# A change to a kernel

A Trainium2 kernel in raw Bass for eight cores. Each change is traced through the code before it is run; then its result is given, and at the end why.

## The inputs

From the reference program:

~~~python
kernel_name = 'mk_conv_seq_d4_conv_nchw512_r2_236206'
~~~

The reference program's inputs, by name, type and shape, before any split over the cores:

~~~text
x: float32 [8, 256, 32, 32]
L0_conv_gn_w: float32 [256]
L0_conv_gn_b: float32 [256]
L0_conv_wq: float32 [256, 256]
L0_conv_bq: float32 [256]
L0_conv_wk: float32 [256, 256]
L0_conv_bk: float32 [256]
L0_conv_wv: float32 [256, 256]
L0_conv_bv: float32 [256]
L0_conv_wp: float32 [256, 256]
L0_conv_bp: float32 [256]
L1_conv_gn_gamma: float32 [256]
L1_conv_gn_beta: float32 [256]
L1_conv_wq: float32 [256, 256]
L1_conv_bq: float32 [256]
L1_conv_wk: float32 [256, 256]
L1_conv_bk: float32 [256]
L1_conv_wv: float32 [256, 256]
L1_conv_bv: float32 [256]
L1_conv_wp: float32 [256, 256]
L1_conv_bp: float32 [256]
L2_conv_Wq: float32 [32, 256]
L2_conv_bq: float32 [32]
L2_conv_Wk: float32 [32, 256]
L2_conv_bk: float32 [32]
L2_conv_Wv: float32 [256, 256]
L2_conv_bv: float32 [256]
L2_conv_gamma: float32 [1]
L3_conv_w_proj: float32 [256, 768]
L3_conv_b_proj: float32 [768]
L3_conv_w_out: float32 [256, 256]
L3_conv_b_out: float32 [256]
~~~

## The kernel

This version passes the check below. Parts that the changes do not touch are left out, as marked.

~~~python
from contextlib import ExitStack
import concourse.bass as bass
from concourse import mybir
F32 = mybir.dt.float32
F32R = mybir.dt.float32r
ALU = mybir.AluOpType
ACT = mybir.ActivationFunctionType
AX_X = mybir.AxisListType.X
CORES = 8
P = 128
C = 256
CT = C // P
N = 1024
NT = N // P
CH = 512
NCH = N // CH
TCH = CH // P
GROUPS = 32
GN_EPS = 1e-6
D = 32
H = 8
HG = P // D
NG = H // HG
ST = 3 * D
SCALE_C = float(C) ** -0.5
SCALE_D = float(D) ** -0.5
DMA = 16
VW = C + 2
BLK = NG * NCH
# ... lines 30 to 32 left out
PAIRS = HG * TCH
SINGLES = NCH * PAIRS
STEP_MAX = SINGLES // NT
LEAD = 4
MAX_FIRST = 4
PV_BANK, DEN_BANK, MAX_BANK = 3, 4, 5
MAX_BANKS = 3
SUM_AT = 4
DIVIDE_AT = 3
DIVIDE_PARTS = 4
ROWS_AT = 4
PROJ_AT = 7
STACKS = [("q", 0, (0,)), ("k", 0, (0,)), ("k", 0, (1,)), ("q", 0, (1,)), ("k", 1, (0, 1)), ("q", 1, (0, 1))]
POOL_STACK = 3
POOL_HEADS = 2
LAG = (2, 2, 3)
SMALL = {}
# ... lines 50 to 56 left out
NS = _at
def build(nc, x, consts, small_dram, w_gn, w2, w3, out):
    ctx = ExitStack()
    with ctx:
        def sb(name, shape, dt=F32):
            return ctx.enter_context(nc.sbuf_tensor(name, shape, dt))
        def sem(name):
            return ctx.enter_context(nc.semaphore(name))
        def sems(name, n):
            return [sem(f"{name}{i}") for i in range(n)]
        banks = ctx.enter_context(nc.psum_tensor("banks", [P, 8, CH], F32))
# ... lines 68 to 72 left out
        PB = 3
# ... lines 74 to 76 left out
        raw = sb("raw", [P, 2, 4, CT, C])
# ... lines 78 to 83 left out
        raw_v2, raw_qk2 = raw2[:, 0:CT * C], raw2[:, CT * C:]
        gamma_wv = raw23[:, RAW3 + RAW2:]
        v_w2 = [sb(f"v_w2_{s}", [P, CT, C], F32R) for s in ("hi", "lo")]
        qk_w2 = [sb(f"qk_w2_{s}", [P, 2, CT, ST], F32R) for s in ("hi", "lo")]
        w_qkv3 = [sb(f"w_qkv3_{s}", [P, 3, CT, C], F32R) for s in ("hi", "lo")]
        out_w = sb("out_w", [P, CT, C])
        small = sb("small", [P, NS])
        ident_mean = sb("ident_mean", [P, 2, P])
        ident, gmean = ident_mean[:, 0, :], ident_mean[:, 1, :]
        ones = sb("ones", [P, D])
        bq_wide = sb("bq_wide", [P, 2, CT, P])
        u_b = sb("u_b", [P, 2, CT])
        o_b = sb("o_b", [P, 3, CT])
        t_b = sb("t_b", [P, 2])
        out_b = sb("out_b", [P, CT])
        def col(l, name):
            at, width = SMALL[l, name]
            return small[:, at:at + width]
        stats = sb("stats", [P, CT, NCH, 6])
        mv = sb("mv", [P, CT, 2])
        gm, dm, vv, ve = (sb(n, [P, CT]) for n in ("gm", "dm", "vv", "ve"))
        neg_half = sb("neg_half", [P, CT])
        neg_one = sb("neg_one", [P, 1])
        neg_scale = sb("neg_scale", [P, 1])
        rstd, gn_s, gn_t = (sb(n, [P, CT]) for n in ("rstd", "gn_s", "gn_t"))
        t_row, row_max, full_max, bias, den, rden = (sb(n, [P, NT]) for n in ("t_row", "row_max", "full_max", "bias", "den", "rden"))
        stacks = [[turned[:, g, 1 - part].rearrange("p (c h) n -> p c h n", c=NCH) for part in range(2)] for g in range(NG)]
        split_at = [a[:, t, :] for a in (u_hi, u_lo) for t in range(CT)]
        split_at += [v.rearrange("p (a j) c -> p a (j c)", a=2)[:, a, :] for v in (v_hi, v_lo) for a in range(2)]
        qk3 = [[(split_at[4 * g + 2 * part], split_at[4 * g + 2 * part + 1]) for part in range(2)] for g in range(NG)]
# ... lines 114 to 124 left out
        consts_loaded, small_loaded, x_loaded = sem("consts_loaded"), sem("small_loaded"), sems("x_loaded", CT)
        wqk_loaded, wvp_loaded, w2_loaded, w3_loaded, out_w_loaded = sems("wqk_loaded", 2), sems("wvp_loaded", 2), sem("w2_loaded"), sem("w3_loaded"), sem("out_w_loaded")
        ones_set, set_for_pool, bq_wide_set = sem("ones_set"), sem("set_for_pool"), sem("bq_wide_set")
        uw_made, vw_made, u_bias_made = (sems(n, 2) for n in ("uw_made", "vw_made", "u_bias_made"))
        uw_hi_done, uw_lo_done, vw_hi_done, vw_lo_done = (sems(n, 2) for n in ("uw_hi_done", "uw_lo_done", "vw_hi_done", "vw_lo_done"))
        u_bias_done, o_bias_made, o_bias_done = (sems(n, 2) for n in ("u_bias_done", "o_bias_made", "o_bias_done"))
        out_b_made, out_b_done = sem("out_b_made"), sem("out_b_done")
        gamma_done, ob2_done = sem("gamma_done"), sem("ob2_done")
        w2_hi, w2_lo, w3_hi, w3_lo = sem("w2_hi"), sem("w2_lo"), sem("w3_hi"), sem("w3_lo")
        chain = sem("chain")
        stats_made = sem("stats_made")
        mv_made, gmean_made, gvar_in, gvar_made, ve_made, rstd_made, norm_made = (
            sems(n, 2) for n in ("mv_made", "gmean_made", "gvar_in", "gvar_made", "ve_made", "rstd_made", "norm_made"))
        h_made = sems("h_made", 2)
        hi_done, lo_done = sems("hi_done", 4), sems("lo_done", 4)
        u_made, u_hi_done, u_lo_done = sems("u_made", 3), sems("u_hi_done", 3), sems("u_lo_done", 3)
        v_made, v_hi_done, v_lo_done, t_made = sems("v_made", 3), sems("v_hi_done", 3), sems("v_lo_done", 3), sems("t_made", 2)
        s_made, bias_set, exp_done, rden_done, p_done = (sems(n, 3) for n in ("s_made", "bias_set", "exp_done", "rden_done", "p_done"))
        turn_made, turned_hi, turned_lo = sems("turn_made", 3), sems("turned_hi", 3), sems("turned_lo", 3)
        acc_made, x_new = sems("acc_made", 3), sems("x_new", 3)
        unit_made, unit_hi, unit_full, unit_lo = sem("unit_made"), sem("unit_hi"), sem("unit_full"), sem("unit_lo")
        stacked, pool_stacked, ones_placed = sems("stacked", len(STACKS)), sem("pool_stacked"), sem("ones_placed")
# ... lines 147 to 151 left out
        inverted, heads_div, proj_made, out_done, stored = (sem(n) for n in ("inverted", "heads_div", "proj_made", "out_done", "stored"))
        def tile(t):
            return slice(t * P, (t + 1) * P)
        def chunk(ch):
            return slice(ch * CH, (ch + 1) * CH)
        def pair(first):
            return banks[:, first:first + 2, :].rearrange("p a n -> p (a n)")
        def value_banks(j2):
            return 4 + 2 * (j2 % 2)
        def turned_half(part, it, half):
            return turned[:, it // TCH, part, half * TCH:(half + 1) * TCH, tile(it % TCH)]
        def turn_bank(half):
            return banks[:, 4 + half, :].rearrange("p (j n) -> p j n", n=P)
        def halves_turned(it, half):
            return NCH * it + half + 1
        VW_BANK = 4
        BIAS_BANK, BIAS = 6, 8
        O_BIAS_BANK = 7
        UNITS = [("q", 0, 0), ("k", 0, 0), ("v", 0, 0), ("v", 0, 1), ("k", 0, 1), ("q", 0, 1),
                 ("q", 1, 0), ("k", 1, 0), ("v", 0, 2), ("v", 0, 3), ("k", 1, 1), ("q", 1, 1)]
        UNIT_BANKS = (0, 1, 6, 7)
        BESIDE = 2
        LATE = 1
        FIRST_BANK = 2
        START3 = [("unit", 2), ("unit", 3), ("unit", 4), ("unit", 5), ("first", 0), ("unit", 6), ("first", 1), ("unit", 7), ("first", 2),
                  ("unit", 8), ("first", 3), ("unit", 9), ("unit", 10)]
        def unit_bank(n):
            return banks[:, UNIT_BANKS[n % len(UNIT_BANKS)], :]
        def qk_before(n):
            return sum(kind != "v" for kind, _, _ in UNITS[:n])
        def unit_whole(k):
            return probs3[PB3 - 1][:, k % HG, :]
        def stack_of(kind, g, ch):
            n = [k == kind and of == g and ch in chunks for k, of, chunks in STACKS].index(True)
            return stacked[n], 3 * DMA * (HG - POOL_HEADS if n == POOL_STACK else HG)
        def unit_index(kind, g, ch):
            return UNITS.index((kind, g, ch))
        RING = []
# ... lines 190 to 193 left out
        def ring(*use):
            n = RING.index(use)
            return n, banks[:, RING_BANK[n], :]
        def ring_before(use):
            return max((n + 1 for n in range(use) if RING_BANK[n] == RING_BANK[use]), default=0)
        def maxima_before(s):
            return min(MAX_FIRST + (STEP_MAX + 2) * s, STEP_MAX * (s + LEAD), (BLK - 1) * SINGLES)
        def maxima_by(s):
            return range(maxima_before(s), maxima_before(s + 1))
        WIDE_FROM = min(s for s in range(STEPS3) if maxima_before(s) == (BLK - 1) * SINGLES) + 1
        four_from = RING.index(("score", WIDE_FROM, 0))
        RING_BANK = [n % RING3 if n < four_from else (MAX_BANK, 0, 1, 2)[(n - four_from) % 4] for n in range(len(RING))]
        def max_bank(c):
            return banks[:, MAX_BANK + c % MAX_BANKS, :]
        def row_bank(n):
            return (ring("rows", n, 0)[1] if n else banks[:, PV_BANK, :])[0:PAIRS, 0:P]
        def proj_bank(t):
            return banks[:, MAX_BANK + 1 + t, :]
        def rows_turned(n):
            return (ring3_full, ring("rows", n, 0)[0] + 1) if n else (rows_made, 1)
        def rows_copied(n):
            return (ring3_free, ring("rows", n, 0)[0] + 1) if n else (rows_done, 1)
        def sum_pairs(s):
            return range((s - SUM_AT) // 2, (s - SUM_AT) // 2 + 1) if s >= SUM_AT and s % 2 == 0 else range(0)
        def stack(eng, n, of_group, done):
            kind, g, chunks = STACKS[n]
            part = "qk".index(kind)
            lo_row, at = (2, 1)[part], slice(chunks[0] * CH, (chunks[-1] + 1) * CH)
            eng.wait_ge(unit_lo, qk_before(unit_index(kind, g, chunks[-1]) + 1))
            for hd in of_group:
                for r in range(3):
                    src = qk3[g][part][r == lo_row][D * hd:D * (hd + 1), at]
                    dst = stacks[g][part][D * r:D * (r + 1), chunks[0]:chunks[-1] + 1, hd, :]
                    src = src.rearrange("p (c n) -> p c n", n=CH)
                    eng.dma_start(dst.bitcast(F32), src.bitcast(F32)).then_inc(done, DMA)
        block = ctx.enter_context(nc.Block())
        @block.sync
        def _(sp):
            sp.dma_start(raw[:, 0, 0:2], w_gn[0][:, 0:2]).then_inc(wqk_loaded[0], DMA)
            sp.dma_start(xa[:, 1, :], x[:, 1, :]).then_inc(x_loaded[1], DMA)
            sp.dma_start(raw[:, 0, 2:4], w_gn[0][:, 2:4]).then_inc(wvp_loaded[0], DMA)
            sp.dma_start(raw[:, 1, 0:2], w_gn[1][:, 0:2]).then_inc(wqk_loaded[1], DMA)
            sp.dma_start(raw[:, 1, 2:4], w_gn[1][:, 2:4]).then_inc(wvp_loaded[1], DMA)
            sp.dma_start(raw2, w2).then_inc(w2_loaded, DMA)
            sp.dma_start(raw3, w3[:, 0:3]).then_inc(w3_loaded, DMA)
            sp.dma_start(out_w[:, :, :], w3[:, 3]).then_inc(out_w_loaded, DMA)
            def place_rows(n):
                sp.wait_ge(*rows_copied(n))
                dst = stacks[n // NCH][0][ST:ST + 1, n % NCH, :, :].rearrange("p h (t q) -> p (h t) q", q=P)
                sp.dma_start(dst.bitcast(F32), max_rows[n % 2].bitcast(F32)).then_inc(rows_placed[n], DMA)
            for n in range(POOL_STACK):
                stack(sp, n, range(HG), stacked[n])
            stack(sp, POOL_STACK, range(POOL_HEADS, HG), stacked[POOL_STACK])
            place_rows(0)
            for n in range(POOL_STACK + 1, len(STACKS)):
                stack(sp, n, range(HG), stacked[n])
            for n in range(1, BLK):
                place_rows(n)
            for ch in range(NCH):
                for t in range(CT):
                    sp.wait_ge(out_done, CT * ch + t + 1)
                    sp.dma_start(out[:, t, chunk(ch)], xa[:, t, chunk(ch)]).then_inc(stored, DMA)
            sp.wait_ge(stored, DMA * NCH * CT)
        @block.tensor
        def _(pe):
            mm = nc.tensor.matmul
            def mm3(dst, lhs, rhs, first, last):
                for n, (i, j) in enumerate(((0, 0), (0, 1), (1, 0))):
                    ins = mm(dst, lhs[i], rhs[j], start=first and n == 0, stop=last and n == 2)
                return ins
            def halves(both, *at):
                return [b[at] for b in both]
            full = slice(0, P)
            h_both, u_both, v_both = (h_hi, h_lo), (u_hi, u_lo), (v_hi, v_lo)
            def make_u_weights(l):
                pe.wait_ge(wqk_loaded[l], DMA)
                if l:
                    pe.wait_ge(exp_done[l - 1], NT)
                for t in range(CT):
                    for m in range(CT):
                        ins = mm(banks[:, 0, t * C:(t + 1) * C], raw[:, l, 0, m, tile(t)], raw[:, l, 1, m, :], start=m == 0, stop=m == CT - 1)
                ins.then_inc(uw_made[l], 1)
            def make_v_weights(l, t):
                if t == 0:
                    pe.wait_ge(wvp_loaded[l], DMA)
                for m in range(CT):
                    mm(banks[:, VW_BANK + t, 0:C], raw[:, l, 2, m, tile(t)], raw[:, l, 3, m, :], start=m == 0, stop=m == CT - 1)
            def make_v_weights_bias(l, t):
                for m in range(CT):
                    ins = mm(banks[:, VW_BANK + t, C:VW], raw[:, l, 0, m, tile(t)], col(l, "bk")[:, m:m + 1].to_broadcast([P, VW - C]), start=m == 0, stop=m == CT - 1)
                ins.then_inc(vw_made[l], 1)
            def make_u_bias(l):
                pe.wait_ge(bq_wide_set, l + 1)
                for t in range(CT):
                    for m in range(CT):
                        mm(banks[:, BIAS_BANK, BIAS + t:BIAS + t + 1], raw[:, l, 1, m, tile(t)], col(l, "bq")[:, m:m + 1], start=m == 0, stop=m == CT - 1)
                for m in range(CT):
                    ins = mm(banks[:, BIAS_BANK, BIAS + CT:BIAS + CT + 1], bq_wide[:, l, m, :], col(l, "bk")[:, m:m + 1], start=m == 0, stop=m == CT - 1)
                ins.then_inc(u_bias_made[l], 1)
            def make_o_bias(l):
                pe.wait_ge(v_lo_done[l], 4)
                for t in range(CT):
                    for m in range(CT):
                        ins = mm(banks[:, O_BIAS_BANK, t:t + 1], raw[:, l, 3, m, tile(t)], col(l, "bv")[:, m:m + 1], start=m == 0, stop=m == CT - 1)
                ins.then_inc(o_bias_made[l], 1)
            def make_out_bias():
                pe.wait_ge(out_w_loaded, DMA)
                pe.wait_ge(v_lo_done[2], 1)
                for t in range(CT):
                    for g in range(NG):
                        ins = mm(banks[:, VW_BANK, t:t + 1], out_w[:, g, tile(t)], col(3, "b")[:, 2 * NG + g:2 * NG + g + 1], start=g == 0, stop=g == NG - 1)
                ins.then_inc(out_b_made, 1)
            def group_mean(l):
                pe.wait_ge(mv_made[l], CT)
                mm(banks[:, 6, 0:CT], gmean, mv[:, :, 0], start=True, stop=True).then_inc(gmean_made[l], 1)
            def group_variance(l):
                pe.wait_ge(gvar_in[l], 1)
                mm(banks[:, 7, 0:CT], gmean, vv[:, :], start=True, stop=True).then_inc(gvar_made[l], 1)
            def convolve_u(l, k):
                which, ch = k % 2, k // 2
                if k == 0:
                    if l < 2:
                        pe.wait_ge(uw_lo_done[l], 1)
                    else:
                        pe.wait_ge(w2_lo, 2)
                        pe.wait_ge(exp_done[l - 1], NT)
                if l < 2:
                    for t in range(CT):
                        pe.wait_ge(hi_done[l], CT * ch + t + 1)
                        for i in range(2):
                            mm(banks[:, k, :], u_w[i][:, t, tile(which)], h_hi[:, t, chunk(ch)], start=t == 0 and i == 0, stop=False)
                    for t in range(CT):
                        pe.wait_ge(lo_done[l], CT * ch + t + 1)
                        ins = mm(banks[:, k, :], u_w[0][:, t, tile(which)], h_lo[:, t, chunk(ch)], start=False, stop=t == CT - 1)
                else:
                    for t in range(CT):
                        pe.wait_ge(lo_done[l], CT * ch + t + 1)
                        ins = mm3(banks[0:ST, k, :], halves(qk_w2, full, which, t), halves(h_both, full, t, chunk(ch)), t == 0, t == CT - 1)
                ins.then_inc(u_made[l], 1)
            def convolve_values(l, j2):
# ... lines 334 to 337 left out
                if j2 == 1 and l:
                    pe.wait_ge(x_new[l - 1], CT * NCH)
                if j2 == 1 and l < 2:
                    pe.wait_ge(u_bias_done[l], 1)
# ... lines 342 to 364 left out
            def turn(l, it):
                pe.wait_ge(p_done[l], it + 1)
                for half in range(NCH):
                    if it == 0:
                        pe.wait_ge(v_lo_done[l], 3)
                    else:
                        pe.wait_ge(turned_lo[l], halves_turned(it - 1, half))
                    for j in range(TCH):
                        ins = nc.tensor.transpose(turn_bank(half)[:, j, :], probs[:, it % PB, tile(half * TCH + j)], ident)
                    ins.then_inc(turn_made[l], 1)
# ... lines 375 to 389 left out
            def attend(l):
                all_keys, early, late = range(NT), range(NT // 2), range(NT // 2, NT)
                if l < 2:
                    for k in range(4):
                        convolve_u(l, k)
                        if l == 0 and k < CT:
                            make_v_weights(0, k)
                            make_v_weights_bias(0, k)
                    convolve_values(l, 0)
                    convolve_values(l, 1)
                else:
                    convolve_u(l, 0)
                    convolve_u(l, 1)
                    convolve_values(l, 0)
                    convolve_values(l, 1)
                    convolve_u(l, 2)
                    convolve_u(l, 3)
                    make_out_bias()
                scores(l, 0)
                scores(l, 1)
                convolve_values(l, 2)
                convolve_values(l, 3)
                for it in range(2, NT):
                    scores(l, it)
                    if l < 2 and it == 2:
                        make_o_bias(l)
                    if it >= LAG[l]:
                        turn(l, it - LAG[l])
                if l < 2:
                    weigh(l, 0, 0, all_keys)
                    turn(l, NT - 2)
                else:
                    weigh(l, 0, 0, early)
                    turn(l, NT - 3)
                    weigh(l, 0, 0, late)
                    turn(l, NT - 2)
                weigh(l, 0, 1, early)
                turn(l, NT - 1)
                weigh(l, 0, 1, late)
                if l < 2:
                    weigh(l, 1, 0, all_keys)
                    weigh(l, 1, 1, all_keys)
            make_u_weights(0)
            pe.wait_ge(consts_loaded, DMA)
            pe.wait_ge(small_loaded, DMA)
            group_mean(0)
            group_variance(0)
            make_u_bias(0)
            attend(0)
            make_u_weights(1)
            group_mean(1)
            make_v_weights(1, 0)
            group_variance(1)
            make_v_weights(1, 1)
            for t in range(CT):
                make_v_weights_bias(1, t)
            make_u_bias(1)
            attend(1)
            attend(2)
            def convolve3(n):
                kind, g, at = UNITS[n]
                dst = unit_bank(n)
                pe.wait_ge(lo_done[3], CT * ((at if kind != "v" else at // 2) + 1))
                if n == 0:
                    pe.wait_ge(w3_lo, 3)
                if BESIDE <= n < 2 * BESIDE:
                    pe.wait_ge(x_new[2], CT + 1 + n - BESIDE)
                if n >= 4:
                    if UNITS[n - 4][0] == "v":
                        pe.wait_ge(unit_hi, n - 3)
                    else:
                        pe.wait_ge(unit_full, qk_before(n - 3))
                if kind == "v":
                    for e in range(2):
                        for t in range(CT):
                            ins = mm3(dst[:, e * C:(e + 1) * C], halves(h_both, full, t, tile(2 * at + e)), halves(w_qkv3, full, 2, t), t == 0, t == CT - 1)
                else:
                    for t in range(CT):
                        ins = mm3(dst, halves(w_qkv3, full, "qk".index(kind), t, tile(g)), halves(h_both, full, t, chunk(at)), t == 0, t == CT - 1)
                ins.then_inc(unit_made, 1)
            def first_maxima(half, t):
                pe.wait_ge(unit_hi, 1 + unit_index("k", 0, half))
                if half or t:
                    pe.wait_ge(first_done, NCH * (half * TCH + t))
                for hd in range(HG):
                    rows = slice(D * hd, D * (hd + 1))
                    ins = mm(banks[:, FIRST_BANK + hd, :], qk3[0][0][0][rows, tile(t)], qk3[0][1][0][rows, chunk(half)], start=True, stop=True)
                    if hd % 2:
                        ins.then_inc(first_made, 1)
# ... lines 479 to 494 left out
            def turn_max3(n):
                pe.wait_ge(head_max_made, n + 1)
                if n:
                    pe.wait_ge(ring3_free, ring_before(ring("rows", n, 0)[0]))
                mm(row_bank(n), head_max[:, n, :], ident, start=True, stop=True).then_inc(rows_turned(n)[0], 1)
# ... lines 500 to 519 left out
            def weigh3(s):
                n, jt = s // NT, s % NT
                pe.wait_ge(ring3_free, ring("score", s, HG - 1)[0] + 1)
                if s == 0:
                    pe.wait_ge(rows_done, 1)
                if jt == 0 and n:
                    pe.wait_ge(pv3_copied, n)
                for hd in range(HG):
                    ins = mm(banks[D * hd:D * (hd + 1), PV_BANK, :], v3[:, jt, (n // NCH * HG + hd) * D:(n // NCH * HG + hd + 1) * D],
                             probs3[s % PB3][:, hd, :], start=jt == 0, stop=jt == NT - 1)
                ins.then_inc(pv3_made, 1)
            def add_denominators(s, first, last):
                for hd in range(HG):
                    ins = mm(banks[D * hd:D * (hd + 1), DEN_BANK, :], ones[:, :], probs3[s % PB3][:, hd, :], start=first, stop=last)
                return ins
            def denominators(k):
                n, at = k // (NT // 2), k % (NT // 2)
                pe.wait_ge(sum3_done, k + 1)
                if at == 0 and n:
                    pe.wait_ge(inverted, (DIVIDE_PARTS - 1) * (n - 1) + 1)
                ins = add_denominators(2 * k, at == 0, at == NT // 2 - 1)
                ins.then_inc(sum3_used, 1)
            def project(ch, t, groups):
                pe.wait_ge(heads_div, groups[-1] * NCH + ch + 1)
                if ch:
                    pe.wait_ge(out_done, t + 1)
                elif t == 0:
                    pe.wait_ge(max3_done, (BLK - 1) * SINGLES)
                for group in groups:
                    ins = mm(proj_bank(t), out_w[:, group, tile(t)], heads[:, group, chunk(ch)], start=group == 0, stop=group == NG - 1)
                if groups[-1] == NG - 1:
                    ins.then_inc(proj_made, 1)
# ... lines 552 to 594 left out
            pe.wait_ge(ring3_free, ring("score", STEPS3 - 1, HG - 1)[0] + 1)
            add_denominators(STEPS3 - 1, False, True).then_inc(den3_made, 1)
            weigh3(STEPS3 - 1)
            for t in range(CT):
                project(1, t, range(1, NG))
        @block.scalar
        def _(act):
            run = nc.scalar.activation
            act.dma_start(xa[:, 0, :], x[:, 0, :]).then_inc(x_loaded[0], DMA)
            act.dma_start(ident_mean[:, :, :], consts).then_inc(consts_loaded, DMA)
            act.dma_start(small[:, :], small_dram).then_inc(small_loaded, DMA)
            def split_u_weights(l):
                act.wait_ge(uw_made[l], 1)
                run(u_w[0].rearrange("p t c -> p (t c)"), banks[:, 0, :], ACT.Copy).then_inc(uw_hi_done[l], 1)
            def split_v_weights(l):
                act.wait_ge(vw_made[l], CT)
                run(v_w[0][:, :, :], banks[:, VW_BANK:VW_BANK + CT, 0:VW], ACT.Copy).then_inc(vw_hi_done[l], 1)
            def normalise(l, ch):
                act.wait_ge(norm_made[l], 1)
                for t in range(CT):
                    run(h_hi[:, t, chunk(ch)], xa[:, t, chunk(ch)], ACT.Identity, bias=gn_t[:, t:t + 1], scale=gn_s[:, t:t + 1]).then_inc(hi_done[l], 1)
            def split_input(l, ch, tiles=range(CT)):
                for t in tiles:
                    act.wait_ge(x_new[l - 1], CT * ch + t + 1)
                    run(h_hi[:, t, chunk(ch)], xa[:, t, chunk(ch)], ACT.Copy).then_inc(hi_done[l], 1)
            def split_u(l, k):
                which, ch = k % 2, k // 2
                act.wait_ge(u_made[l], k + 1)
                if l < 2:
                    if k == 0:
                        act.wait_ge(u_bias_done[l], 1)
                    run(u_hi[:, which, chunk(ch)], banks[:, k, :], ACT.Identity, bias=u_b[:, l, which:which + 1]).then_inc(u_hi_done[l], 1)
                else:
                    run((q2, k2)[which][:, chunk(ch)], banks[0:ST, k, :], ACT.Identity, bias=col(2, ("bq", "bk")[which])[0:ST, :]).then_inc(u_hi_done[l], 1)
            def split_values(l, j2):
                act.wait_ge(v_made[l], j2 + 1)
                first = value_banks(j2)
                run(v_hi[:, 2 * j2:2 * j2 + 2, :], banks[:, first:first + 2, 0:C], ACT.Copy).then_inc(v_hi_done[l], 1)
            def exps(l, it):
                act.wait_ge(bias_set[l], it + 1)
                if it >= PB:
                    act.wait_ge(turn_made[l], halves_turned(it - PB, NCH - 1))
                run(probs[:, it % PB, :], pair(2 * (it % 2)), ACT.Exp, bias=bias[:, it:it + 1], scale=SCALE_C if l < 2 else 1.0,
                    accum_out=den[:, it:it + 1]).then_inc(exp_done[l], 1)
            def split_turned(l, it):
                for half in range(NCH):
                    act.wait_ge(turn_made[l], halves_turned(it, half))
                    run(turned_half(0, it, half), turn_bank(half), ACT.Copy).then_inc(turned_hi[l], 1)
            def attend(l):
                if l < 2:
                    if l:
                        split_v_weights(l)
                    for k in range(4):
                        split_u(l, k)
                        if l == 0 and k == 1:
                            split_v_weights(l)
                    split_values(l, 0)
                    split_values(l, 1)
                else:
                    split_u(l, 0)
                    split_u(l, 1)
                    split_values(l, 0)
                    split_values(l, 1)
                    split_u(l, 2)
                    split_u(l, 3)
                exps(l, 0)
                split_values(l, 2)
                exps(l, 1)
                split_values(l, 3)
                for it in range(2, NT):
                    if it > 2:
                        if it >= LAG[l]:
                            split_turned(l, it - LAG[l])
                        exps(l, it)
                    else:
                        exps(l, it)
                        if it >= LAG[l]:
                            split_turned(l, it - LAG[l])
                for it in range(NT - LAG[l], NT):
                    split_turned(l, it)
            split_u_weights(0)
            normalise(0, 0)
            normalise(0, 1)
            attend(0)
            act.wait_ge(w2_loaded, DMA)
            run(qk_w2[0].rearrange("p a t c -> p (a t c)"), raw_qk2, ACT.Copy).then_inc(w2_hi, 1)
            act.wait_ge(gamma_done, 1)
            run(v_w2[0].rearrange("p t c -> p (t c)"), gamma_wv, ACT.Copy).then_inc(w2_hi, 1)
            split_u_weights(1)
            normalise(1, 0)
            normalise(1, 1)
            attend(1)
            split_input(2, 0)
            act.wait_ge(w3_loaded, DMA)
            for part in range(3):
                run(w_qkv3[0][:, part], raw3[:, part], ACT.Copy).then_inc(w3_hi, 1)
            split_input(2, 1)
            attend(2)
            split_input(3, 0)
            def unit_high(n):
                kind, g, at = UNITS[n]
                act.wait_ge(unit_made, n + 1)
                if kind == "v":
                    run(v3[:, 2 * at:2 * at + 2, :].rearrange("p t c -> p (t c)"), unit_bank(n), ACT.Copy).then_inc(unit_hi, 1)
                else:
                    part = "qk".index(kind)
                    run(qk3[g][part][0][:, chunk(at)], unit_bank(n), ACT.Identity, bias=col(3, "b")[:, part * NG + g:part * NG + g + 1]).then_inc(unit_hi, 1)
            def unit_entire(n):
                kind, g, at = UNITS[n]
                if kind == "v":
                    return
                part, k = "qk".index(kind), qk_before(n)
                if k >= HG:
                    act.wait_ge(unit_lo, k - HG + 1)
                run(unit_whole(k), unit_bank(n), ACT.Identity, bias=col(3, "b")[:, part * NG + g:part * NG + g + 1]).then_inc(unit_full, 1)
            def copy_rows(n):
                act.wait_ge(*rows_turned(n))
                if n >= 2:
                    act.wait_ge(rows_placed[n - 2], DMA)
                run(max_rows[n % 2], row_bank(n), ACT.Copy, scale=-1.0).then_inc(rows_copied(n)[0], 1)
            def exp3(s):
                if s == PB3 - 1:
# ... lines 717 to 724 left out
                for hd in range(HG):
                    use, src = ring("score", s, hd)
                    act.wait_ge(ring3_full, use + 1)
                    run(probs3[s % PB3][:, hd, :], src, ACT.Exp, scale=SCALE_D).then_inc(ring3_free, 1)
            def copy_heads(n):
                act.wait_ge(pv3_made, (n + 1) * NT)
                if n:
                    act.wait_ge(heads_div, n)
                run(heads_raw, banks[:, PV_BANK, :], ACT.Copy).then_inc(pv3_copied, 1)
            for n in range(BESIDE):
                unit_high(n)
# ... lines 736 to 746 left out
                n, jt = s // NT, s % NT
                exp3(s)
                if jt == 0 and n:
                    copy_heads(n - 1)
                if jt == ROWS_AT and n + 1 < BLK:
                    copy_rows(n + 1)
        @block.gpsimd
        def _(pool):
            tt = nc.gpsimd.tensor_tensor
            pool.wait_ge(set_for_pool, 1)
            pool.wait_ge(small_loaded, DMA)
            for l in range(2):
                tt(bq_wide[:, l, :, :], ones[:, 0:1].unsqueeze(2).to_broadcast([P, CT, P]), col(l, "bq").unsqueeze(2).to_broadcast([P, CT, P]),
                   ALU.mult).then_inc(bq_wide_set, 1)
            def attend(l):
                for it in range(NT):
                    pool.wait_ge(exp_done[l], it + 1)
                    tt(rden[:, it:it + 1], den[:, it:it + 1], neg_one[:, :], ALU.pow).then_inc(rden_done[l], 1)
                    pool.wait_ge(rden_done[l], it + 1)
                    tt(probs[:, it % PB, :], probs[:, it % PB, :], rden[:, it:it + 1].to_broadcast([P, N]), ALU.mult).then_inc(p_done[l], 1)
            for l in range(3):
                if l < 2:
                    pool.wait_ge(ve_made[l], 1)
                    tt(rstd[:, :], ve[:, :], neg_half[:, :], ALU.pow).then_inc(rstd_made[l], 1)
                if l == 0:
                    pool.wait_ge(w2_loaded, DMA)
                    tt(gamma_wv, raw_v2, col(2, "gamma").to_broadcast([P, CT * C]), ALU.mult).then_inc(gamma_done, 1)
                attend(l)
            def place_ones(g):
                pool.wait_ge(acc_made[2], CT * (g + 1))
                nc.gpsimd.memset(stacks[g][1][ST:ST + 1, :, :].bitcast(F32), 1.0).then_inc(ones_placed, 1)
                pool.wait_ge(ones_placed, g + 1)
            def unit_low(n):
                kind, g, at = UNITS[n]
                if kind == "v":
                    return
                hi, lo = qk3[g]["qk".index(kind)]
                pool.wait_ge(unit_full, qk_before(n) + 1)
                tt(lo[:, chunk(at)], unit_whole(qk_before(n)), hi[:, chunk(at)].bitcast(F32), ALU.subtract).then_inc(unit_lo, 1)
            place_ones(0)
            for n in range(BESIDE):
                unit_low(n)
            pool.wait_ge(hi_done[3], CT + 1)
            tt(h_lo[:, 0, chunk(1)], xa[:, 0, chunk(1)], h_hi[:, 0, chunk(1)].bitcast(F32), ALU.subtract).then_inc(lo_done[3], 1)
            for n in range(BESIDE, len(UNITS)):
                unit_low(n)
                if UNITS[n] == ("q", 0, 1):
                    stack(pool, POOL_STACK, range(POOL_HEADS), pool_stacked)
            pool.wait_ge(unit_lo, qk_before(len(UNITS)))
            for g in range(1, NG):
                place_ones(g)
            def sum_pair(k):
                pool.wait_ge(ring3_free, ring("score", 2 * k + 1, HG - 1)[0] + 1)
                pool.wait_ge(pv3_made, 2 * k + 1)
                both, other = (probs3[s % PB3].rearrange("p h n -> p (h n)") for s in (2 * k, 2 * k + 1))
                tt(both, both, other, ALU.add).then_inc(sum3_done, 1)
            def divide_heads(n):
                pool.wait_ge(inverted, (DIVIDE_PARTS - 1) * (n + 1))
                pool.wait_ge(pv3_copied, n + 1)
                tt(heads[:, n // NCH, chunk(n % NCH)], heads_raw, rden3[:, :], ALU.mult).then_inc(heads_div, 1)
            for k in range(STEPS3 // 2 - 1):
                sum_pair(k)
                if k % (NT // 2) == 1 and k > 1:
                    divide_heads(k // (NT // 2) - 1)
        @block.vector
        def _(dve):
            tt, ts, stt = nc.vector.tensor_tensor, nc.vector.tensor_scalar, nc.vector.scalar_tensor_tensor
            links = [0]
            def link(ins):
                links[0] += 1
                ins.then_inc(chain, 1)
                dve.wait_ge(chain, links[0])
            nc.vector.memset(neg_half[:, :], -0.5)
            nc.vector.memset(neg_one[:, :], -1.0)
            nc.vector.memset(ones[:, :], 1.0).then_inc(set_for_pool, 1)
            link(nc.vector.memset(neg_scale[:, :], -SCALE_C))
            def statistics(ch, tiles=range(CT)):
                for t in tiles:
                    nc.vector.bn_stats(stats[:, t, ch, :], xa[:, t, chunk(ch)]).then_inc(stats_made, 1)
            def normalise(l):
                dve.wait_ge(stats_made, (l + 1) * CT * NCH)
                for t in range(CT):
                    nc.vector.bn_aggr(mv[:, t, :], stats[:, t, :, :].rearrange("p a s -> p (a s)")).then_inc(mv_made[l], 1)
                dve.wait_ge(gmean_made[l], 1)
                tt(dm[:, :], mv[:, :, 0], banks[:, 6, 0:CT], ALU.subtract).then_inc(chain, 1)
                nc.vector.tensor_copy(gm[:, :], banks[:, 6, 0:CT])
                links[0] += 1
                dve.wait_ge(chain, links[0])
                link(tt(dm[:, :], dm[:, :], dm[:, :], ALU.mult))
                tt(vv[:, :], dm[:, :], mv[:, :, 1], ALU.add).then_inc(gvar_in[l], 1)
                dve.wait_ge(gvar_made[l], 1)
                ts(ve[:, :], banks[:, 7, 0:CT], GN_EPS, None, ALU.add).then_inc(ve_made[l], 1)
                if l:
                    split_u_weights(l)
                dve.wait_ge(rstd_made[l], 1)
                link(tt(gn_s[:, :], rstd[:, :], col(l, "gn_w"), ALU.mult))
                for t in range(CT):
                    ins = stt(out=gn_t[:, t:t + 1], in0=gm[:, t:t + 1], scalar=gn_s[:, t:t + 1], in1=col(l, "gn_b")[:, t:t + 1],
                              op0=ALU.mult, op1=ALU.subtract, reverse1=True)
                ins.then_inc(norm_made[l], 1)
                dve.wait_ge(norm_made[l], 1)
            def split_normalised(l, ch):
                for t in range(CT):
                    ts(h[:, t, chunk(ch)], xa[:, t, chunk(ch)], gn_s[:, t:t + 1], gn_t[:, t:t + 1], ALU.mult, ALU.add).then_inc(h_made[l], 1)
                if l == 0 and ch == 0:
                    split_u_weights(0)
                for t in range(CT):
                    part = ch * CT + t + 1
                    dve.wait_ge(h_made[l], part)
                    dve.wait_ge(hi_done[l], part)
                    tt(h_lo[:, t, chunk(ch)], h[:, t, chunk(ch)], h_hi[:, t, chunk(ch)].bitcast(F32), ALU.subtract).then_inc(lo_done[l], 1)
            def split_input(l, ch, tiles=range(CT)):
                for t in tiles:
                    dve.wait_ge(hi_done[l], ch * CT + t + 1)
                    tt(h_lo[:, t, chunk(ch)], xa[:, t, chunk(ch)], h_hi[:, t, chunk(ch)].bitcast(F32), ALU.subtract).then_inc(lo_done[l], 1)
            def split_u_weights(l):
                dve.wait_ge(uw_hi_done[l], 1)
                tt(u_w[1].rearrange("p t c -> p (t c)"), banks[:, 0, :], u_w[0].rearrange("p t c -> p (t c)").bitcast(F32), ALU.subtract).then_inc(uw_lo_done[l], 1)
            def split_v_weights(l):
                dve.wait_ge(vw_hi_done[l], 1)
                tt(v_w[1][:, :, :], banks[:, VW_BANK:VW_BANK + CT, 0:VW], v_w[0][:, :, :].bitcast(F32), ALU.subtract).then_inc(vw_lo_done[l], 1)
            def keep_u_bias(l):
                dve.wait_ge(u_bias_made[l], 1)
                nc.vector.tensor_copy(u_b[:, l, :], banks[:, BIAS_BANK, BIAS:BIAS + CT])
                nc.vector.tensor_copy(t_b[:, l:l + 1], banks[:, BIAS_BANK, BIAS + CT:BIAS + CT + 1]).then_inc(u_bias_done[l], 1)
            def keep_o_bias(l):
                dve.wait_ge(o_bias_made[l], 1)
                tt(o_b[:, l, :], banks[:, O_BIAS_BANK, 0:CT], col(l, "bp"), ALU.add).then_inc(o_bias_done[l], 1)
            def keep_out_bias():
                dve.wait_ge(out_b_made, 1)
                tt(out_b[:, :], banks[:, VW_BANK, 0:CT], col(3, "b_out"), ALU.add).then_inc(out_b_done, 1)
# ... lines 878 to 888 left out
            def split_values(l, j2):
                first = value_banks(j2)
                dve.wait_ge(v_hi_done[l], j2 + 1)
                if l < 2:
                    ts(t_row[:, 2 * j2:2 * j2 + 2].unsqueeze(2), banks[:, first:first + 2, C:C + 1], t_b[:, l:l + 1], None, ALU.add).then_inc(t_made[l], 1)
                tt(v_lo[:, 2 * j2:2 * j2 + 2, :], banks[:, first:first + 2, 0:C], v_hi[:, 2 * j2:2 * j2 + 2, :].bitcast(F32), ALU.subtract).then_inc(v_lo_done[l], 1)
            def row_maximum(l, it):
                at = slice(it, it + 1)
                dve.wait_ge(s_made[l], it + 1)
                link(nc.vector.tensor_reduce(row_max[:, at], pair(2 * (it % 2)), AX_X, ALU.max))
                if l < 2:
                    dve.wait_ge(t_made[l], it // 2 + 1)
                    link(tt(full_max[:, at], row_max[:, at], t_row[:, at], ALU.add))
                    stt(out=bias[:, at], in0=full_max[:, at], scalar=t_row[:, at], in1=neg_scale[:, :], op0=ALU.subtract, op1=ALU.mult).then_inc(bias_set[l], 1)
                else:
                    ts(bias[:, at], row_max[:, at], -1.0, None, ALU.mult).then_inc(bias_set[l], 1)
            def split_turned(l, it):
                for half in range(NCH):
                    dve.wait_ge(turned_hi[l], halves_turned(it, half))
                    tt(turned_half(1, it, half), turn_bank(half), turned_half(0, it, half).bitcast(F32), ALU.subtract).then_inc(turned_lo[l], 1)
            def finish(l, ch, mt):
                dve.wait_ge(acc_made[l], ch * CT + mt + 1)
                stt(out=xa[:, mt, chunk(ch)], in0=banks[:, 6 + mt, :], scalar=o_b[:, l, mt:mt + 1], in1=xa[:, mt, chunk(ch)],
                    op0=ALU.add, op1=ALU.add).then_inc(x_new[l], 1)
            def attend(l):
                if l < 2:
                    if l:
                        split_v_weights(l)
                    for k in range(4):
                        split_u(l, k)
                        if l == 0 and k == 1:
                            split_v_weights(l)
                    split_values(l, 0)
                    split_values(l, 1)
                else:
                    split_u(l, 0)
                    split_u(l, 1)
                    split_values(l, 0)
                    split_values(l, 1)
                    split_u(l, 2)
                    split_u(l, 3)
                    keep_out_bias()
                row_maximum(l, 0)
                row_maximum(l, 1)
                split_values(l, 2)
                if l < 2:
                    split_values(l, 3)
                for it in range(2, NT):
                    row_maximum(l, it)
                    if l < 2 and it == 2:
                        keep_o_bias(l)
                    if l == 2 and it == 2:
                        split_values(l, 3)
                    if it >= LAG[l]:
                        split_turned(l, it - LAG[l])
                if l == 2:
                    split_turned(l, NT - 3)
                finish(l, 0, 0)
                split_turned(l, NT - 2)
                split_turned(l, NT - 1)
                finish(l, 0, 1)
# ... lines 950 to 985 left out
            def row_max3(c):
                n, m = 1 + c // SINGLES, c % SINGLES
                dve.wait_ge(max3_made, c + 1)
                nc.vector.tensor_reduce(half_max[:, n % 2, m // NCH, m % NCH:m % NCH + 1], max_bank(c), AX_X, ALU.max).then_inc(max3_done, 1)
                if m == SINGLES - 1:
                    dve.wait_ge(max3_done, c + 1)
                    join_halves(n)
            def join_halves(n):
                nc.vector.tensor_reduce(head_max[:, n, :], half_max[:, n % 2, :, :], AX_X, ALU.max).then_inc(head_max_made, 1)
            def first_maxima(half, t):
                of_heads = half_max[:, 0, :, half].rearrange("p (h t) -> p h t", h=HG)
                for at in range(0, HG, 2):
                    dve.wait_ge(first_made, NCH * (half * TCH + t) + at // 2 + 1)
                    nc.vector.tensor_reduce(of_heads[:, at:at + 2, t], banks[:, FIRST_BANK + at:FIRST_BANK + at + 2, :], AX_X, ALU.max).then_inc(first_done, 1)
# ... lines 1000 to 1014 left out
            def divide_last():
                n = BLK - 1
                dve.wait_ge(inverted, (DIVIDE_PARTS - 1) * BLK)
                dve.wait_ge(pv3_made, STEPS3)
                tt(heads[:, n // NCH, chunk(n % NCH)], banks[:, PV_BANK, :], rden3[:, :], ALU.mult).then_inc(heads_div, 1)
            def add_projection(ch, t):
                dve.wait_ge(proj_made, ch * CT + t + 1)
                stt(out=xa[:, t, chunk(ch)], in0=proj_bank(t), scalar=out_b[:, t:t + 1], in1=xa[:, t, chunk(ch)],
                    op0=ALU.add, op1=ALU.add).then_inc(out_done, 1)
# ... lines 1024 to 1053 left out
def kernel(**inputs):
# ... lines 1055 to 1059 left out
    def tiles(w):
        return w.reshape(-1, P, w.shape[-1]).transpose(1, 0, 2)
    def columns(v):
        return v.reshape(-1, P).T
# ... lines 1064 to 1069 left out
    for l, (gn_w, gn_b) in enumerate((("gn_w", "gn_b"), ("gn_gamma", "gn_beta"))):
# ... lines 1071 to 1074 left out
    small += [np.tile(inputs[f"L2_conv_{name}"], P // D).reshape(P, 1) for name in ("bq", "bk")]
# ... lines 1076 to 1079 left out
    stacked = [tiles(np.tile(inputs[f"L2_conv_{name}"].T, (1, 3))).reshape(P, CT * ST) for name in ("Wq", "Wk")]
# ... lines 1081 to 1084 left out
    aps = {name: nc.dram_tensor(f"in_{name}", a.shape, F32, kind="ExternalInput").ap() for name, a in arrays.items()}
    x = nc.dram_tensor("in_x", (P, CT, N), F32, kind="ExternalInput").ap()
    out = nc.dram_tensor("out", (P, CT, N), F32, kind="ExternalOutput").ap()
# ... lines 1088 to 1093 left out
~~~

## The check

Each version is built for the chip and then run in the instruction-level simulator with its race detector on. The run must end, and the outputs must be finite and agree with the reference within bounds. A version can fail by a data race, a semaphore race, a deadlock, NaN or inf, wrong values, a read of memory that it has not written, or a refusal by the build. The simulator fills memory that was never written with NaN and refuses most reads of bytes that still belong to an earlier tile.

## Change 1, to the kernel above

~~~diff
--- before.py
+++ after.py
@@ -90,6 +90,7 @@
         small = sb("small", [P, NS])
         ident_mean = sb("ident_mean", [P, 2, P])
         ident, gmean = ident_mean[:, 0, :], ident_mean[:, 1, :]
+        dev_mean = sb("dev_mean", [P, P])
         ones = sb("ones", [P, D])
         bq_wide = sb("bq_wide", [P, 2, CT, P])
         u_b = sb("u_b", [P, 2, CT])
@@ -101,7 +102,7 @@
             return small[:, at:at + width]
         stats = sb("stats", [P, CT, NCH, 6])
         mv = sb("mv", [P, CT, 2])
-        gm, dm, vv, ve = (sb(n, [P, CT]) for n in ("gm", "dm", "vv", "ve"))
+        gm, vv, ve = (sb(n, [P, CT]) for n in ("gm", "vv", "ve"))
         neg_half = sb("neg_half", [P, CT])
         neg_one = sb("neg_one", [P, 1])
         neg_scale = sb("neg_scale", [P, 1])
@@ -133,8 +134,9 @@
         w2_hi, w2_lo, w3_hi, w3_lo = sem("w2_hi"), sem("w2_lo"), sem("w3_hi"), sem("w3_lo")
         chain = sem("chain")
         stats_made = sem("stats_made")
-        mv_made, gmean_made, gvar_in, gvar_made, ve_made, rstd_made, norm_made = (
-            sems(n, 2) for n in ("mv_made", "gmean_made", "gvar_in", "gvar_made", "ve_made", "rstd_made", "norm_made"))
+        dev_mean_set = sem("dev_mean_set")
+        mv_made, dmean_made, gmean_made, gvar_in, gvar_made, ve_made, rstd_made, norm_made = (
+            sems(n, 2) for n in ("mv_made", "dmean_made", "gmean_made", "gvar_in", "gvar_made", "ve_made", "rstd_made", "norm_made"))
         h_made = sems("h_made", 2)
         hi_done, lo_done = sems("hi_done", 4), sems("lo_done", 4)
         u_made, u_hi_done, u_lo_done = sems("u_made", 3), sems("u_hi_done", 3), sems("u_lo_done", 3)
@@ -166,6 +168,7 @@
             return NCH * it + half + 1
         VW_BANK = 4
         BIAS_BANK, BIAS = 6, 8
+        DMEAN_BANK, GMEAN_BANK, GVAR_BANK = 1, 2, 7
         O_BIAS_BANK = 7
         UNITS = [("q", 0, 0), ("k", 0, 0), ("v", 0, 0), ("v", 0, 1), ("k", 0, 1), ("q", 0, 1),
                  ("q", 1, 0), ("k", 1, 0), ("v", 0, 2), ("v", 0, 3), ("k", 1, 1), ("q", 1, 1)]
@@ -282,11 +285,14 @@
                 for m in range(CT):
                     ins = mm(banks[:, VW_BANK + t, C:VW], raw[:, l, 0, m, tile(t)], col(l, "bk")[:, m:m + 1].to_broadcast([P, VW - C]), start=m == 0, stop=m == CT - 1)
                 ins.then_inc(vw_made[l], 1)
-            def make_u_bias(l):
-                pe.wait_ge(bq_wide_set, l + 1)
-                for t in range(CT):
+            def make_u_bias(l, tiles):
+                if l:
+                    pe.wait_ge(x_new[l - 1], CT + 1)
+                for t in tiles:
                     for m in range(CT):
                         mm(banks[:, BIAS_BANK, BIAS + t:BIAS + t + 1], raw[:, l, 1, m, tile(t)], col(l, "bq")[:, m:m + 1], start=m == 0, stop=m == CT - 1)
+            def make_t_bias(l):
+                pe.wait_ge(bq_wide_set, l + 1)
                 for m in range(CT):
                     ins = mm(banks[:, BIAS_BANK, BIAS + CT:BIAS + CT + 1], bq_wide[:, l, m, :], col(l, "bk")[:, m:m + 1], start=m == 0, stop=m == CT - 1)
                 ins.then_inc(u_bias_made[l], 1)
@@ -305,10 +311,13 @@
                 ins.then_inc(out_b_made, 1)
             def group_mean(l):
                 pe.wait_ge(mv_made[l], CT)
-                mm(banks[:, 6, 0:CT], gmean, mv[:, :, 0], start=True, stop=True).then_inc(gmean_made[l], 1)
+                pe.wait_ge(dev_mean_set, 1)
+                mm(banks[:, DMEAN_BANK, 0:CT], dev_mean[:, :], mv[:, :, 0], start=True, stop=True).then_inc(dmean_made[l], 1)
+                mm(banks[:, GMEAN_BANK, 0:CT], gmean, mv[:, :, 0], start=True, stop=True).then_inc(gmean_made[l], 1)
+                mm(banks[:, GVAR_BANK, 0:CT], gmean, mv[:, :, 1], start=True, stop=False)
             def group_variance(l):
                 pe.wait_ge(gvar_in[l], 1)
-                mm(banks[:, 7, 0:CT], gmean, vv[:, :], start=True, stop=True).then_inc(gvar_made[l], 1)
+                mm(banks[:, GVAR_BANK, 0:CT], gmean, vv[:, :], start=False, stop=True).then_inc(gvar_made[l], 1)
             def convolve_u(l, k):
                 which, ch = k % 2, k // 2
                 if k == 0:
@@ -434,16 +443,19 @@
             pe.wait_ge(small_loaded, DMA)
             group_mean(0)
             group_variance(0)
-            make_u_bias(0)
+            make_u_bias(0, range(CT))
+            make_t_bias(0)
             attend(0)
             make_u_weights(1)
+            make_u_bias(1, [0])
             group_mean(1)
-            make_v_weights(1, 0)
-            group_variance(1)
-            make_v_weights(1, 1)
             for t in range(CT):
                 make_v_weights_bias(1, t)
-            make_u_bias(1)
+            group_variance(1)
+            for t in range(CT):
+                make_v_weights(1, t)
+            make_u_bias(1, [1])
+            make_t_bias(1)
             attend(1)
             attend(2)
             def convolve3(n):
@@ -609,9 +621,12 @@
             def split_v_weights(l):
                 act.wait_ge(vw_made[l], CT)
                 run(v_w[0][:, :, :], banks[:, VW_BANK:VW_BANK + CT, 0:VW], ACT.Copy).then_inc(vw_hi_done[l], 1)
+            def square_deviations(l):
+                act.wait_ge(dmean_made[l], 1)
+                run(vv[:, :], banks[:, DMEAN_BANK, 0:CT], ACT.Square).then_inc(gvar_in[l], 1)
             def normalise(l, ch):
-                act.wait_ge(norm_made[l], 1)
                 for t in range(CT):
+                    act.wait_ge(norm_made[l], t + 1)
                     run(h_hi[:, t, chunk(ch)], xa[:, t, chunk(ch)], ACT.Identity, bias=gn_t[:, t:t + 1], scale=gn_s[:, t:t + 1]).then_inc(hi_done[l], 1)
             def split_input(l, ch, tiles=range(CT)):
                 for t in tiles:
@@ -673,6 +688,7 @@
                 for it in range(NT - LAG[l], NT):
                     split_turned(l, it)
             split_u_weights(0)
+            square_deviations(0)
             normalise(0, 0)
             normalise(0, 1)
             attend(0)
@@ -681,6 +697,7 @@
             act.wait_ge(gamma_done, 1)
             run(v_w2[0].rearrange("p t c -> p (t c)"), gamma_wv, ACT.Copy).then_inc(w2_hi, 1)
             split_u_weights(1)
+            square_deviations(1)
             normalise(1, 0)
             normalise(1, 1)
             attend(1)
@@ -753,6 +770,8 @@
         @block.gpsimd
         def _(pool):
             tt = nc.gpsimd.tensor_tensor
+            pool.wait_ge(consts_loaded, DMA)
+            tt(dev_mean[:, :], ident, gmean, ALU.subtract).then_inc(dev_mean_set, 1)
             pool.wait_ge(set_for_pool, 1)
             pool.wait_ge(small_loaded, DMA)
             for l in range(2):
@@ -828,23 +847,17 @@
                 for t in range(CT):
                     nc.vector.bn_aggr(mv[:, t, :], stats[:, t, :, :].rearrange("p a s -> p (a s)")).then_inc(mv_made[l], 1)
                 dve.wait_ge(gmean_made[l], 1)
-                tt(dm[:, :], mv[:, :, 0], banks[:, 6, 0:CT], ALU.subtract).then_inc(chain, 1)
-                nc.vector.tensor_copy(gm[:, :], banks[:, 6, 0:CT])
-                links[0] += 1
-                dve.wait_ge(chain, links[0])
-                link(tt(dm[:, :], dm[:, :], dm[:, :], ALU.mult))
-                tt(vv[:, :], dm[:, :], mv[:, :, 1], ALU.add).then_inc(gvar_in[l], 1)
+                nc.vector.tensor_copy(gm[:, :], banks[:, GMEAN_BANK, 0:CT])
                 dve.wait_ge(gvar_made[l], 1)
-                ts(ve[:, :], banks[:, 7, 0:CT], GN_EPS, None, ALU.add).then_inc(ve_made[l], 1)
+                ts(ve[:, :], banks[:, GVAR_BANK, 0:CT], GN_EPS, None, ALU.add).then_inc(ve_made[l], 1)
                 if l:
                     split_u_weights(l)
                 dve.wait_ge(rstd_made[l], 1)
                 link(tt(gn_s[:, :], rstd[:, :], col(l, "gn_w"), ALU.mult))
                 for t in range(CT):
-                    ins = stt(out=gn_t[:, t:t + 1], in0=gm[:, t:t + 1], scalar=gn_s[:, t:t + 1], in1=col(l, "gn_b")[:, t:t + 1],
-                              op0=ALU.mult, op1=ALU.subtract, reverse1=True)
-                ins.then_inc(norm_made[l], 1)
-                dve.wait_ge(norm_made[l], 1)
+                    stt(out=gn_t[:, t:t + 1], in0=gm[:, t:t + 1], scalar=gn_s[:, t:t + 1], in1=col(l, "gn_b")[:, t:t + 1],
+                        op0=ALU.mult, op1=ALU.subtract, reverse1=True).then_inc(norm_made[l], 1)
+                dve.wait_ge(norm_made[l], CT)
             def split_normalised(l, ch):
                 for t in range(CT):
                     ts(h[:, t, chunk(ch)], xa[:, t, chunk(ch)], gn_s[:, t:t + 1], gn_t[:, t:t + 1], ALU.mult, ALU.add).then_inc(h_made[l], 1)
~~~

### Trace

1. Hunks, in order.
- SBUF: `dev_mean` [P, P] added (512 bytes per partition); `dm` dropped (8 bytes).
- Semaphores: `dev_mean_set` and a pair `dmean_made` added.
- Constants: `DMEAN_BANK, GMEAN_BANK, GVAR_BANK = 1, 2, 7`; the mean leaves bank 6 for bank 2.
- `make_u_bias` takes a tile list and, for l = 1, waits on `x_new[0]` >= 3; `make_t_bias` split off, with `bq_wide_set` and the `u_bias_made` increment.
- `group_mean` issues three matmuls (banks 1, 2, 7); `group_variance` accumulates into bank 7.
- PE main order for layer 1: u bias tile 0, means, both `make_v_weights_bias`, variance, both `make_v_weights`, u bias tile 1, t bias.
- ACT: `square_deviations` writes `vv`; `normalise` waits `norm_made` per tile.
- Pool: `dev_mean = ident - gmean`.
- DVE: the `dm`/`vv` chain removed; `norm_made` now incremented per tile.

2. `dev_mean`: Pool waits `consts_loaded` >= 16, then `tt(dev_mean[:, :], ident, gmean, ALU.subtract)`, all SBUF, fp32. PE waits `dev_mean_set` >= 1 before reading it. It is written once and never changes, so the same wait in layer 1 is sound. Growth is about half a KiB.

3. Does the arithmetic hold? The old input was `vv = dm*dm + mv[:, :, 1]`, with `dm = mean - gmean`. Now bank 1 receives `dev_mean.T @ mean`, the identity part giving the mean and the group part the group mean; ACT squares it into `vv`. Bank 7 gets gmean applied to `mv[:, :, 1]` with start=True, then gmean applied to `vv` with start=False. The sum is the same. Nothing with start=True reaches bank 7 between the two: in layer 0 the calls are adjacent, and in layer 1 only `make_v_weights_bias` intervenes, in banks 4 and 5. The Trainium skill's PSUM page confines the clearing of `has_written` to the bank of the output, so the open group survives.

4. Are banks 1 and 2 free? In layer 0 nothing used them earlier. Their next writer is `convolve_u(0, 1)` and `(0, 2)`, behind `hi_done[0]`, which follows `norm_made[0]`. DVE reaches that only after `gvar_made[0]`, which follows `gvar_in[0]` (ACT's read of bank 1), and after its own earlier copy of bank 2. In layer 1, `make_u_weights(1)` waits `exp_done[0]` >= 8, so the exps reading banks 0 to 3 have finished; their row maxima came before `bias_set`. Closed by that wait.

5. `vv` and `mv` reuse. ACT writes `vv` in layer 1 after `dmean_made[1]`, from a PE matmul later than the `vv` read of layer 0. `bn_aggr` for layer 1 follows DVE's wait on `gvar_made[0]`, so the layer 0 reads of `mv` are complete. `mv[:, :, 1]` is written by `bn_aggr` before `mv_made` reaches 2.

6. Removed chain waits: is `gm` visible to the `stt` that reads it? `gm` is copied, then `ts(ve...)` follows on DVE and increments `ve_made`; Pool waits on it and raises `rstd_made`, on which DVE waits. The VectorE queue is strict FIFO, and the round trip rests on the completion of a later DVE instruction. `gn_s` goes through `link`. `norm_made` reaches 1 and 2 with the two `stt`s, and ACT waits t + 1 before reading column t; DVE waits 2. These counts agree.

7. Bank 6 in layer 1. `make_u_bias(1, [0])` waits `x_new[0]` >= 3. Projection order is (0,0), (0,1), (1,0), (1,1), and the first two `finish` calls printed follow it; with the third being (1,0), bank 6 has been read. The remaining `finish` lines are left out, but the count CT + 1 matches `ch * CT + mt + 1`. The tile 1 group at column 9 clears bits only, so the finished data at column 8 stays. `make_t_bias` is last and its increment covers both.

8. Deadlock check for layer 1: PE raises `uw_made[1]` before waiting on `x_new[0]`; DVE raises that without needing ACT's `square_deviations`. ACT then does `split_u_weights(1)`, `square_deviations(1)` and `normalise`; PE waits only for `gvar_in[1]`. No cycle appears.

9. Reordered V weights. `make_v_weights(l, t)` writes `banks[:, VW_BANK + t, 0:C]` and carries no `then_inc`. `make_v_weights_bias(l, t)` writes columns C:VW and ends with `ins.then_inc(vw_made[l], 1)`. In layer 0 `convolve_u` is followed by weights k then bias k, so each increment comes after its weights. In layer 1 the order is now bias 0 (`vw_made[1]` = 1), bias 1 (= 2), `group_variance(1)`, then weights 0 and weights 1 with no increment.

10. Who waits? ACT's `split_v_weights(1)` has `act.wait_ge(vw_made[l], CT)`, that is >= 2, then reads `banks[:, VW_BANK:VW_BANK + CT, 0:VW]`, all of columns 0 to 257 in banks 4 and 5. That value is reached before a single weight matmul of layer 1 has been issued.

11. Could another path order it? ACT's earlier waits in this stretch are `uw_made[1]`, `dmean_made[1]` and `norm_made[1]`. The last goes back through DVE's `rstd_made[1]`, Pool's `ve_made[1]` and DVE's `gvar_made[1]` to the matmul of `group_variance(1)`, which PE issues before both `make_v_weights`. `u_bias_made[1]` comes after the weights, but ACT first waits on `u_bias_done[1]` in `split_u(1, 0)`, after `split_v_weights(1)` (`if l: split_v_weights(l)` heads `attend`). So no semaphore from the weight matmuls, or from anything later on PE, reaches ACT before its read. DVE's `split_v_weights(1)` waits only on `vw_hi_done[1]`, ACT's increment, and reads the same banks unordered too.

12. Timing does not close it. ACT runs four normalising activations of 512 columns first, so the data may well have landed, but no wait says so. The same skill page on PSUM asks that accesses be guarded by semaphore per bank, and warns that TensorE writing while ScalarE reads one bank × quadrant is a collision.

13. Parts of `convolve_values`, `split_u`, `scores` and `weigh` are left out; none lies between `square_deviations(1)` and ACT's read in `split_v_weights(1)`, so the verdict does not rest on them.

14. Weighing: banks, accumulation flags, variance algebra and the new semaphore counts hold. The fault is in layer 1: `vw_made[1]` reaches 2 before PE writes columns 0:C of banks 4 and 5, leaving ACT's and DVE's reads unordered with those writes on every schedule. Values may come out right, so wrong numbers rank below. The forecast is a data race report on the PSUM V-weight banks.

Verdict before the run: it fails with a data race (chance of passing: 4 in 100).

### Result

The version failed with a data race.

~~~text
PsumBankConflict: PSUM bank conflict (core 0): Activation READ(banks) and the earlier PE WRITE(banks) both use PSUM bank 4, partitions 0-31, and nothing orders them: the earlier instruction is PE instruction #370 and engine Activation is only synchronized with PE instructions through #368.
Prior Instruction I-596 :  PE Matmult out=[dt.float32@banks_set+2048:[[4096, 128], [1, 256]]] in=[dt.float32@raw_set+3840:[[4096, 128], [1, 256]], dt.float32@raw_set+3328:[[4096, 128], [1, 128]]] start_tensor_calc=False stop_tensor_calc=True tile_size=(128, 128) tile_position=(0, 0) 
Current Instruction I-2330 : ACT Activation wait:S[vw_made1]>=2 out=[dt.float32r@v_w_hi_set:[[516, 128], [1, 516]]] in=[dt.float32@banks_set+2048:[[4096, 128], [512, 2], [1, 258]], 0, 1, 0] func=ActivationFunctionType.Copy  update:S[vw_hi_done1]++1
~~~

## Trying a fix

Step 9 found it: the message's PE #370 is `make_v_weights(1, 0)` at m = 1 in bank 4, ACT is covered only through #368, `group_variance(1)`. In layer 1 `vw_made[1]` can come from the weight matmuls; moving only the increment keeps the new order.

~~~diff
--- before.py
+++ after.py
@@ -281,9 +281,12 @@
                     pe.wait_ge(wvp_loaded[l], DMA)
                 for m in range(CT):
-                    mm(banks[:, VW_BANK + t, 0:C], raw[:, l, 2, m, tile(t)], raw[:, l, 3, m, :], start=m == 0, stop=m == CT - 1)
+                    ins = mm(banks[:, VW_BANK + t, 0:C], raw[:, l, 2, m, tile(t)], raw[:, l, 3, m, :], start=m == 0, stop=m == CT - 1)
+                if l:
+                    ins.then_inc(vw_made[l], 1)
             def make_v_weights_bias(l, t):
                 for m in range(CT):
                     ins = mm(banks[:, VW_BANK + t, C:VW], raw[:, l, 0, m, tile(t)], col(l, "bk")[:, m:m + 1].to_broadcast([P, VW - C]), start=m == 0, stop=m == CT - 1)
-                ins.then_inc(vw_made[l], 1)
+                if l == 0:
+                    ins.then_inc(vw_made[l], 1)
             def make_u_bias(l, tiles):
                 if l:
~~~

In each layer the increment now sits on the later of the two groups, so `vw_made[l]` >= 2 covers all columns of banks 4 and 5, and DVE follows through `vw_hi_done`. The total stays 2. The weights' start flag clears only bits, so the bias columns keep their data. PE needs nothing from ACT's V split before raising the count, so no cycle arises. A second fault behind left-out lines is the remaining risk, and it looks small. Chance of passing: 90 in 100.

The patched version passed the check.

The run confirms that the increment on the layer 1 weight matmuls orders the reads; the patched version was not run on a chip. The patch cures the fault, adds no wait and keeps the new order on PE. What it gives up is one fixed place for the increment, which now depends on `l`. Calling `make_v_weights_bias(1, t)` after both `make_v_weights(1, t)` would also mend it, but would take back that part of the change.

## Why change 1 failed

The deciding rule is the message's: two engines on one PSUM bank need an order, and a semaphore gives it only if the counted increment follows the write.

In layer 1 of the earlier passing kernel both weight groups preceded the bias groups on PE. PE completes matmuls in program order, so the second bias increment covered them.

On a chip, the PSUM page says an overlapping TensorE write and ScalarE read collide, with error 1004 and wrong data. A read that came earlier would take old contents. ACT's four `normalise` activations may hide this, but only by timing (not run).

The trace in hindsight. The forecast before the first run was right, and steps 9 and 10 decided it, with step 11 right that no other path brings ACT past `group_variance(1)`.

Step 8 is false in "PE waits only for `gvar_in[1]`": in that stretch PE also waits for `mv_made[1]` >= 2, `dev_mean_set` >= 1, `wvp_loaded[1]` >= 16 and `bq_wide_set` >= 2. None of these needs a later PE instruction, so no cycle follows.

Steps 11 and 14 also call DVE's read in `split_v_weights(1)` unordered, which the printed code does not settle. DVE's `keep_u_bias(1)` waits for `u_bias_made[1]`, which PE raises after the V weights, and its call is left out. If it precedes `attend(1)`, DVE's read is ordered; the message names only ACT's.

Step 7 rested on left-out `finish` calls for its third call being (1,0). The patched version passes with the new banks, the split variance and the `x_new[0]` wait unchanged, which settles those doubts for the simulator only.

To carry over. When producer groups that share one completion semaphore are reordered, check that the increment meeting each consumer's count still follows every write to the bytes the consumer reads, and in PSUM every write to their bank in the same quadrants, unless another wait orders them. A matmul group without its own increment is covered by a later matmul's increment on the same in-order engine.
